# A change to a kernel

A Trainium2 kernel in raw Bass. Each change is traced through the code before it is run; then its result is given, and at the end why.

## The inputs

From the reference program:

~~~python
kernel_name = 'mk_gnn_preln_d4_gnn_r8_101bf7'
~~~

The reference program's inputs, by name, type and shape:

~~~text
x: float32 [12500, 16]
src: int32 [400000]
dst: int32 [400000]
edge_attr_16: float32 [400000, 16]
edge_attr_8: float32 [400000, 8]
edge_type_230: int32 [400000]
node_vec1: float32 [12500, 1]
L0_gnn_rel_weight: float32 [230, 16, 16]
L0_gnn_loop_weight: float32 [16, 16]
L0_gnn_rel_emb: float32 [230, 16]
L1_gnn_W_msg_tp: float32 [16, 8, 16]
L1_gnn_W_msg_lin: float32 [16, 16]
L1_gnn_W_upd_tp: float32 [16, 16, 16]
L1_gnn_W_upd_lin: float32 [16, 16]
L2_gnn_W_gcn: float32 [16, 48]
L2_gnn_W1: float32 [48, 32]
L2_gnn_b1: float32 [32]
L2_gnn_W2: float32 [32, 16]
L2_gnn_b2: float32 [16]
L3_gnn_W1: float32 [16, 256]
L3_gnn_b1: float32 [256]
L3_gnn_W2: float32 [256, 256]
L3_gnn_b2: float32 [256]
L3_gnn_root: float32 [16, 16]
L3_gnn_bias: float32 [16]
L3_gnn_gamma: float32 [16]
L3_gnn_beta: float32 [16]
~~~

## The kernel

This version passes the check below. Parts that the changes do not touch are left out, as marked.

~~~python
from contextlib import ExitStack
import concourse.bass as bass
from concourse import mybir
ALU = mybir.AluOpType
ACT = mybir.ActivationFunctionType
AX = mybir.AxisListType
F32 = mybir.dt.float32
I32 = mybir.dt.int32
BF16 = mybir.dt.bfloat16
MAX = bass.bass_isa.ReduceOp.max
ds = bass.ds
P = 128
N = 12500
E = 400000
D = 16
R = 230
DE = 8
NB = -(-N // P)
NP = NB * P
GB = 7
NG = NB // GB
G = 5
SUP = E // (P * G)
S = 5
TC = S * G
CH = SUP // S
PAIRS = CH // 2
WIN = 128
ACCN = NP + P
VW = 32
LEFT = "hmhmlh"
RIGHT = "hhmmhl"
K6 = 6 * D + 3
HROW = D + 3 * D // 2
TROW = R * D
PIECE = 2 * 368
NPIECE = TROW // PIECE
C = 0.01
SQC = 0.1
EPS = 1e-6
MIN_NORM = 1e-10
BALL_EPS = 1e-5
LN_EPS = 1e-5
NORM_MSG = 1.0 / float((D * DE) ** 0.5)
NORM_UPD = 1.0 / D
NORM_LIN = 0.25
FAST, GENERAL = "sorted", "general"
W_BANK = (2, 3, 5, 2, 3)
W_AGO = (2, 2, 5, 3, 3)
YW = D * DE
ATANH_TERMS = 10
WEIGHT_DMAS = 5 * GB + 2 * GB + 4 + 2 + 5 + 6 + 3 + 1
SEQS = [("loop", NG, GB * D, 2), ("table1", NG, GB * YW, 2), ("msg_lin", NG, GB * D, 2), ("update", NG, GB * 256, 1),
        ("upd_lin", NG, GB * D, 2), ("gcn1", NG, GB * 32, 2), ("gcn2", -(-NB // 4), 4 * D, 2),
        ("bias_w", NG, GB * D, 2), ("root", NG, GB * D, 2)]
SEQ_GROUPS = {n: g for n, g, _, _ in SEQS}
SEQ_COLS = {n: c for n, _, c, _ in SEQS}
SEQ_SLOTS = {n: s for n, _, _, s in SEQS}
SEQ = {n: sum(g for _, g, _, _ in SEQS[:i]) for i, (n, _, _, _) in enumerate(SEQS)}
def gnn_kernel(nc, t, out):
    ctx = ExitStack()
    with ctx:
        def sb(name, shape, dt=F32):
            return ctx.enter_context(nc.sbuf_tensor(name, shape, dt))
        def sem(name):
            return ctx.enter_context(nc.semaphore(name))
        def flat(a):
            return a.rearrange("p b w -> p (b w)")
        msg_tab = nc.dram_tensor("message_table", [NP * R, D], F32)
        y_tab = nc.dram_tensor("layer1_table", [NP + WIN, YW], F32)
        z_tab = nc.dram_tensor("layer2_table", [NP, D], F32)
        h_tab = nc.dram_tensor("layer3_table", [NP, HROW], F32)
        wc_dram = nc.dram_tensor("layer2_weight", [D, 32], F32)
        acc16 = [nc.dram_tensor(f"acc16_{g}", [ACCN, D], F32) for g in range(G)]
        acc32 = [nc.dram_tensor(f"acc32_{g}", [ACCN, VW], F32) for g in range(G)]
        x = sb("x", [P, NB, D])
        h = sb("h", [P, NB, D])
        src = sb("src", [P, SUP, G], I32)
        dst = sb("dst", [P, SUP, G], I32)
        tix = sb("tix", [P, SUP, G], I32)
        rel = sb("rel", [P, SUP, G])
        base_i = sb("base_i", [P, SUP + 3], I32)
        base_p = sb("base_p", [P, SUP])
# ... lines 84 to 91 left out
        part = sb("part", [P, 1])
# ... lines 93 to 96 left out
        fits = sb("fits", [P, 2])
        flag = sb("flag", [P, 1], I32)
# ... lines 99 to 108 left out
        cbd = sb("cbd", [P, GB * 32])
# ... lines 110 to 112 left out
        wc = sb("wc", [D, 32])
# ... lines 114 to 174 left out
        ps = ctx.enter_context(nc.psum_tensor("ps", [P, 8, 512], F32))
        psf = ps[:, :, :].rearrange("p b n -> p (b n)")
        cleared, consts, x_in, weights_in, idx_in, iota_done = (
            sem("cleared"), sem("consts"), sem("x_in"), sem("weights_in"), sem("idx_in"), sem("iota_done"))
        rel_in = sem("rel_in")
        base_asked, base_done = sem("base_asked"), sem("base_done")
        range_ready, range_reduced, flag_ready = sem("range_ready"), sem("range_reduced"), sem("flag_ready")
# ... lines 182 to 190 left out
        wc_done, wc_copied, wc_stored, cbd_in = sem("wc_done"), sem("wc_copied"), sem("wc_stored"), sem("cbd_in")
# ... lines 192 to 210 left out
                def s(name):
                    name = f"L{layer}_{name}"
                    if name not in loop_sems:
                        loop_sems[name] = sem(name)
                    return loop_sems[name]
# ... lines 216 to 246 left out
        def by_tile(a):
            return a.rearrange("(s p g) -> p s g", p=P, g=G)
        def by_tile_rows(a):
            return a.rearrange("(s p g) w -> p s (g w)", p=P, g=G)
        def node_rows(a):
            return a[0:NP, :].rearrange("(p b) w -> p (b w)", p=P)
        def run_chunks(eng, body, peel=False):
            if peel:
                body(0, 0, False)
                body(0, 1, False)
            with eng.Fori(int(peel), PAIRS) as k:
                body(k, 0, False)
                body(k, 1, False)
            body(PAIRS, 0, True)
        def either(eng, layer, fn):
            fit = eng.value_load(flag[0:1, 0:1], min_val=0, max_val=1)
            with eng.If(fit > 0):
                fn(loops[layer, FAST])
            with eng.Else():
                fn(loops[layer, GENERAL])
        def slot_of(par, j):
            return (S * par + j) % 2
        def slot_count(k, par, j):
            return S * k + (S * par + j) // 2 + 1
        def table_piece(par, i):
            q = 2 * ((NPIECE * par + i) % 2)
            return ps[:, q:q + 2, 0:PIECE // 2]
        def ea_blocks(par, first):
            return ea6[:, par, :, 0:4 * D].rearrange("p t (a w) -> p t a w", a=2)[:, :, :, first * D:first * D + D]
        def group_out(name, g):
            n, slots = SEQ_COLS[name], SEQ_SLOTS[name]
            first = 2 * (g % slots)
            banks = max(1, n // 448)
            if banks == 1:
                return ps[:, first, 0:n]
            return ps[:, first:first + banks, 0:448]
        def turn_out(g, cols):
            return ps[0:cols, 6 + g % 2, 0:P]
        block = ctx.enter_context(nc.Block())
        @block.sync
        def _(sp):
# ... lines 288 to 290 left out
            sp.wait_ge(cleared, 1)
            sp.dma_start(flat(x[0:last, :, :]), t["x"][0:full, :].rearrange("(p b) d -> p (b d)", b=NB)).then_inc(x_in, 16)
            sp.dma_start(flat(x[last:last + 1, 0:N - full, :]),
                         flat_x[full * D:N * D].rearrange("(a n) -> a n", a=1)).then_inc(x_in, 16)
            for tile, name in ((dst, "dst"), (src, "src"), (tix, "edge_type_230")):
                sp.dma_start(tile[:, :, :], by_tile(t[name])).then_inc(idx_in, 16)
            sp.dma_start(wt[0:D, :].rearrange("k (r o) -> k r o", o=D),
                         t["L0_gnn_rel_weight"].rearrange("r i o -> i r o")).then_inc(rel_in, 16)
            for q in range(3):
                sp.dma_start(wt[6 * D + q:6 * D + q + 1, :], t["L0_gnn_rel_emb"].rearrange("(a r) o -> a (r o)", a=1)).then_inc(rel_in, 16)
            sp.wait_ge(rel_in, 64)
            for q in range(1, 6):
                sp.dma_start(wt[D * q:D * q + D, :], wt[0:D, :]).then_inc(rel_in, 16)
            for s in t_stored:
                sp.sem_inc(s, 16)
            tdram = msg_tab[:, :].rearrange("(p b r) w -> p b (r w)", p=P, b=NB)
            with sp.Fori(0, NB // 2) as k:
                for par in range(2):
                    b = 2 * k + par
                    sp.wait_ge(t_evA, 3 * b + 4)
                    sp.wait_ge(t_evD, 2 * b + 3)
                    sp.dma_start(tdram[:, ds(b, 1), :], tbuf[:, par:par + 1, :]).then_inc(t_stored[par], 16)
            def edges(L):
                if L.dedupe:
                    sp.wait_ge(acc_cleared, L.layer + 1)
                    for g in range(G):
                        sp.dma_start(L.acc[g][:, :].rearrange("(p n) w -> p (n w)", p=P),
                                     accT[:, 0:ACCN // P * L.width]).then_inc(L.acc_zeroed, 16)
                def load_ea(k, par):
                    c = 2 * k + par
                    sp.wait_ge(L.ea_ready, c + 1)
                    sp.dma_start(ea[:, par, :, :].rearrange("p (s g) w -> p s (g w)", g=G),
                                 by_tile_rows(t["edge_attr_16"])[:, ds(S * c, S), :]).then_inc(L.ea_in[par], 16)
                def body(k, par, last):
                    c = 2 * k + par
                    if L.layer == 1:
                        sp.wait_ge(L.ea_free, c + 1)
                        sp.dma_start(ea8[:, par, :, :].rearrange("p (s g) w -> p s (g w)", g=G),
                                     by_tile_rows(t["edge_attr_8"])[:, ds(S * c, S), :]).then_inc(L.ea_in[par], 16)
                    if L.layer == 3 and not last:
                        load_ea(k + par, 1 - par)
# ... lines 332 to 336 left out
                    for j in range(S):
# ... lines 338 to 341 left out
                        if L.pick:
                            sp.dma_start(drow[:, slot, :], t["dst"][ds(s * P * G, P * G)].partition_broadcast(P))\
                              .then_inc(L.keys_in[slot], 16)
                            sp.wait_ge(L.picked, s + 1)
                            sp.dma_start(ywin[:, slot, :], y_tab[ds(bases[j + 1], WIN), :]).then_inc(L.ywin_in[slot], 16)
                if L.layer == 3:
                    load_ea(0, 0)
                if L.dedupe or L.layer == 3:
                    run_chunks(sp, body)
                if L.dedupe:
                    w = L.width * NB
                    sp.wait_ge(L.loop_done, 1)
                    for g in range(4):
                        sp.dma_start(accT[:, g * w:(g + 1) * w], node_rows(L.acc[g])).then_inc(L.acc_loaded, 16)
                    sp.wait_ge(L.agg_done, 1)
                    sp.dma_start(accT[:, 0:w], node_rows(L.acc[4])).then_inc(L.acc_loaded, 16)
            sp.wait_ge(flag_ready, 1)
            either(sp, 0, edges)
            for g in range(NG):
                sp.wait_ge(product_used, SEQ["table1"] + g + 1)
                sp.dma_start(node_rows(y_tab)[:, g * GB * YW:(g + 1) * GB * YW],
                             gout[:, (g % 2) * GB * YW:(g % 2 + 1) * GB * YW]).then_inc(y_stored[g % 2], 16)
            sp.dma_start(y_tab[NP:NP + WIN, :], ones[:, :]).then_inc(table_stored, 16)
            for s in y_stored:
                sp.wait_ge(s, 16 * (NG // 2))
# ... lines 367 to 380 left out
        def _(pool):
# ... lines 382 to 397 left out
            def before_dma():
                pool.sem_inc(pool_turn, 1)
            def edges(L):
                def gather(k, par):
                    c = 2 * k + par
                    pool.wait_ge(L.idx_staged, c + 1)
                    pool.wait_ge(L.rows_free, c + 1)
                    before_dma()
                    o = rows3 if L.layer == 3 else rows
                    for i in range(TC):
                        pool.indirect_dma_start(o[:, par, i, :], None, L.table[:, :],
                                                bass.IndirectOffsetOnAxis(ap=ibuf[:, par, i:i + 1], axis=0))\
                            .then_inc(L.gathered[par], 16)
                def gather_y(k, par, j):
                    s, slot = S * (2 * k + par) + j, slot_of(par, j)
                    pool.wait_ge(L.idx_staged, 2 * k + par + 1)
                    pool.wait_ge(L.rows_free, s + 1)
                    before_dma()
                    for g in range(G):
                        pool.indirect_dma_start(yrow[:, slot, g, :], None, L.table[:, :],
                                                bass.IndirectOffsetOnAxis(ap=ibuf[:, par, G * j + g:G * j + g + 1], axis=0))\
                            .then_inc(L.gathered[slot], 16)
# ... lines 420 to 435 left out
                def body(k, par, last):
                    if L.layer == 1:
                        for j in range(S):
# ... lines 439 to 441 left out
                            scatter(k, par, j)
                        return
                    if L.window:
                        gather(k, par)
                        return
                    if not last:
                        gather(k + par, 1 - par)
                    for j in range(S):
# ... lines 450 to 462 left out
                if L.dedupe:
                    for g in range(G):
                        pool.wait_ge(L.scattered[g], 16 * SUP)
                    pool.sem_inc(L.loop_done, 1)
            pool.wait_ge(flag_ready, 1)
# ... lines 468 to 470 left out
        def _(act):
            act.wait_ge(cleared, 1)
            small_in = lambda o, i: act.dma_start(o, i).then_inc(weights_in, 16)
            for q, name in enumerate(("L0_gnn_loop_weight", "L1_gnn_W_msg_lin", "L1_gnn_W_upd_lin", None, "L3_gnn_root")):
                w = t["L3_gnn_b2"].rearrange("(i o) -> i o", o=D) if name is None else t[name]
                for b in range(GB):
                    small_in(wbd[D * b:D * b + D, q, D * b:D * b + D], w)
            for b in range(GB):
                small_in(ybd[D * b:D * b + D, YW * b:YW * (b + 1)], t["L1_gnn_W_msg_tp"].rearrange("i j h -> i (j h)"))
                small_in(ubd[D * b:D * b + D, 256 * b:256 * (b + 1)], t["L1_gnn_W_upd_tp"].rearrange("i h k -> i (h k)"))
            for b in range(4):
                small_in(w2bd[32 * b:32 * b + 32, D * b:D * b + D], t["L2_gnn_W2"])
            with nc.allow_non_contiguous_dma(reason="768 numbers, once"):
                small_in(wgT[:, :], t["L2_gnn_W_gcn"].rearrange("i k -> k i"))
            small_in(w1g[:, :], t["L2_gnn_W1"])
            for tile, name in ((b1g, "L2_gnn_b1"), (b2g, "L2_gnn_b2"), (bias3, "L3_gnn_bias"),
                               (gamma3, "L3_gnn_gamma"), (beta3, "L3_gnn_beta")):
                small_in(tile[:, :], t[name].partition_broadcast(P))
            for q in range(6):
                small_in(w1raw[D * q:D * q + D, :], t["L3_gnn_W1"])
            for q in range(3):
                small_in(w1raw[6 * D + q:6 * D + q + 1, :], t["L3_gnn_b1"].rearrange("(a n) -> a n", a=1))
            small_in(w2x[:, :, :], t["L3_gnn_W2"].rearrange("(a k) n -> k a n", a=2))
            act.wait_ge(wc_copied, 1)
            act.dma_start(wc_dram[:, :], wc[:, :]).then_inc(wc_stored, 16)
            act.wait_ge(wc_stored, 16)
            for b in range(GB):
                act.dma_start(cbd[D * b:D * b + D, 32 * b:32 * b + 32], wc_dram[:, :]).then_inc(cbd_in, 16)
            asked = [0]
            def fn(func, o, i, scale=1.0):
                asked[0] += 1
                act.wait_ge(fn_asked, asked[0])
                act.activation(o, i, func, scale=scale).then_inc(fn_done, 1)
            fn(ACT.Sqrt, nv[1][:, :], nv[0][:, :])
            act.sem_inc(t_evA, 1)
            with act.Fori(0, NB // 2) as k:
                for par in range(2):
                    b = 2 * k + par
                    act.wait_ge(t_stored[par], 16 * k + 16)
                    for i in range(0, NPIECE, 2):
                        act.wait_ge(t_prod, NPIECE * b + i + 1)
                        act.activation(tbuf[:, par, i * PIECE:(i + 1) * PIECE].rearrange("p (a n) -> p a n", a=2),
                                       table_piece(par, i), ACT.Copy).then_inc(t_evA, 1)
            def ea_step_h(L, k, par):
                c = 2 * k + par
                act.wait_ge(L.ea_in[par], 16 * (k + 1))
                if not (isinstance(c, int) and c < 2):
                    act.wait_ge(L.ea_turned, S * (c - 1))
                x3 = ea[:, par, :, :]
                act.activation(ea_blocks(par, 0), x3.unsqueeze(2).to_broadcast([P, TC, 2, D]), ACT.Copy)
                act.activation(ea6[:, par, :, 5 * D:6 * D], x3, ACT.Copy)
                act.drain()
                act.sem_inc(L.ea_h, 1)
            def ea_step_m(L, k, par):
                act.wait_ge(L.ea_rest, 2 * (2 * k + par) + 1)
                act.activation(ea_blocks(par, 1), rest[:, :, :].unsqueeze(2).to_broadcast([P, TC, 2, D]), ACT.Copy)
                act.drain()
                act.sem_inc(L.ea_h, 1)
            def ea_step_l(L, k, par):
                act.wait_ge(L.ea_rest, 2 * (2 * k + par) + 2)
                act.activation(ea6[:, par, :, 4 * D:5 * D], rest[:, :, :], ACT.Copy).then_inc(L.ea_ready, 1)
            def edges(L):
# ... lines 533 to 538 left out
                def copy_turned(s, slot):
                    act.wait_ge(L.ea_turned, s + 1)
                    act.activation(eaT[:, slot, :], ps[0:K6, 4, 0:G * P // 2].bitcast(BF16), ACT.Copy)\
                       .then_inc(L.ea_copied, 1)
                if L.in_parts:
                    copy_turned(0, 0)
                def body(k, par, last):
# ... lines 546 to 599 left out
        def _(pe):
# ... lines 601 to 604 left out
            mm.then_inc(base_done, 1)
            pe.wait_ge(weights_in, 16 * WEIGHT_DMAS)
            pe.matmul(ps[0:D, 2, 0:32], wgT[:, :], w1g[:, :], start=True, stop=True).then_inc(wc_done, 1)
            def turn(par, n):
                pe.wait_ge(t_staged, n)
                pe.transpose(ps[0:K6, 6 + par, 0:P // 2].bitcast(BF16), stg[:, par, :], ident_b[:, :]).then_inc(t_turned, 1)
            def column(k, par, last):
                b = 2 * k + par
# ... lines 613 to 633 left out
                def turn(g):
                    a = lhs(g)
                    pe.transpose(turn_out(g, a.shape[1]), a, ident[:, :]).then_inc(turned, 1)
# ... lines 637 to 654 left out
            def group_of(a):
                return lambda g: flat(a[:, GB * g:GB * g + GB, :])
            def edges(L):
# ... lines 658 to 661 left out
                if L.pick:
                    pe.sem_inc(L.picked, 2)
                def window(k, par, j):
                    s, slot = S * (2 * k + par) + j, slot_of(par, j)
                    pe.wait_ge(L.matrix_ready, s + 1)
# ... lines 667 to 690 left out
                def pick(k, par, j):
                    s, slot = S * (2 * k + par) + j, slot_of(par, j)
                    pe.wait_ge(L.pick_ready, s + 1)
                    pe.wait_ge(L.ywin_in[slot], 16 * slot_count(k, par, j))
                    for g in range(G):
                        a = 1024 * slot + YW * g
                        mm = pe.matmul(psf[:, a:a + YW], picks[:, slot, g:G * P:G], ywin[:, slot, :], start=True, stop=True)
                    mm.then_inc(L.picked, 1)
                def turn_ea(k, par, j):
                    if j == 0:
                        pe.wait_ge(L.ea_ready, 2 * k + par + 3)
                    for q in range(G):
                        mm = pe.transpose(ps[0:K6, 4, q * P // 2:(q + 1) * P // 2].bitcast(BF16),
                                          ea6[:, par, G * j + q, :], ident_b[:, :])
                    mm.then_inc(L.ea_turned, 1)
                def hidden(k, par, i):
                    c, j, g = 2 * k + par, i // G, i % G
                    s, slot = S * c + j, slot_of(par, j)
                    if g == 0:
                        if not L.in_parts:
                            turn_ea(k, par, j)
                        pe.wait_ge(L.ea_copied, s + 1)
                    ts = (par + i) % 2
                    for a in range(2):
                        mm = pe.matmul(ps[:, ts, P * a:P * a + P], w1[:, P * a:P * a + P], eaT[:, slot, P * g:P * g + P],
                                       start=True, stop=True)
                    mm.then_inc(L.hid_done, 1)
                def edge_weights(k, par, i):
                    n = TC * (2 * k + par) + i
                    ts = (par + i) % 2
                    pe.wait_ge(L.relu_done, n + 1)
                    pe.wait_ge(L.w_used, n + 6 - W_AGO[i % G])
                    for a in range(2):
                        mm = pe.matmul(ps[:, W_BANK[i % G], 0:256], hid[:, ts, P * a:P * a + P], w2x[:, a, :],
                                       start=(a == 0), stop=(a == 1))
                    mm.then_inc(L.w_done, 1)
# ... lines 727 to 772 left out
                if L.window:
                    pe.wait_ge(L.sums_taken, SUP + 2)
                    for n in range(NB):
                        q, r = n // 14, n % 14
# ... lines 777 to 790 left out
            sequence("upd_lin", group_of(big), wbd[:, 2, :])
            pe.wait_ge(cbd_in, 16 * GB)
            either(pe, 2, edges)
            sequence("gcn1", group_of(big), cbd[:, :])
# ... lines 795 to 802 left out
        def _(dve):
            tt, ts_, stt = dve.tensor_tensor, dve.tensor_scalar, dve.scalar_tensor_tensor
            asked = [0]
            def ask(ins=None):
                dve.drain()
                dve.sem_inc(fn_asked, 1)
                asked[0] += 1
                dve.wait_ge(fn_done, asked[0])
            def total(o, i, op=ALU.add):
                dve.tensor_reduce(o, i, AX.X, op)
            def each(v, d=D):
                return v.unsqueeze(2).to_broadcast([P, v.shape[1], d])
            def squares(o, i):
                tt(agg[:, :, 0:D], i, i, ALU.mult)
                dve.drain()
                total(o, agg[:, :, 0:D])
                dve.drain()
            def layer_norm():
                total(nv[0][:, :], x[:, :, :])
                dve.drain()
                ts_(nv[0][:, :], nv[0][:, :], 1.0 / D, None, ALU.mult)
                dve.drain()
                tt(h[:, :, :], x[:, :, :], each(nv[0][:, :]), ALU.subtract)
                dve.drain()
                squares(nv[0][:, :], h[:, :, :])
                ts_(nv[0][:, :], nv[0][:, :], 1.0 / D, LN_EPS, ALU.mult, ALU.add)
                ask()
                dve.reciprocal(nv[2][:, :], nv[1][:, :])
                dve.drain()
                tt(h[:, :, :], h[:, :, :], each(nv[2][:, :]), ALU.mult)
                dve.drain()
                ts_(h[:, :, :], h[:, :, :], 0.0, None, ALU.max)
                dve.drain()
            def clipped(o, i):
                ts_(o, i, MIN_NORM, None, ALU.max)
            dve.memset(x[:, :, :], 0.0)
            dve.memset(wbd[:, :, :], 0.0)
            for tile in (ybd, ubd, cbd, w2bd):
                dve.memset(tile[:, :], 0.0)
            dve.memset(ea6[:, :, :, :], 1.0)
# ... lines 843 to 846 left out
            dve.tensor_copy(part[:, :], part_i[:, :])
            ts_(junk[:, :], part_i[:, :], float(NP), None, ALU.add)
            ts_(mask[:, :], mask_i[:, :], float(N), None, ALU.is_lt)
            dve.wait_ge(consts, 1)
# ... lines 851 to 854 left out
            for tile, letter, bias_row in ((in_h, "h", 0), (in_m, "m", 1), (in_l, "l", 2)):
# ... lines 856 to 863 left out
                dve.drain()
            def right_parts(o, w, a, b):
                dve.tensor_copy(a, w)
                dve.drain()
                tt(w, w, a, ALU.subtract)
                dve.drain()
                dve.tensor_copy(b, w)
                dve.drain()
                tt(w, w, b, ALU.subtract)
                ts_(o, a, in_h[0:K6, :], None, ALU.mult)
                dve.drain()
                stt(o, b, in_m[0:K6, :], o, ALU.mult, ALU.add)
                dve.drain()
                stt(o, w, in_l[0:K6, :], o, ALU.mult, ALU.add)
                dve.drain()
            def left_parts(x3, rest3, hm, mm_, l, h2):
                twice = [P, x3.shape[1], 2, D]
                dve.tensor_copy(hm, x3.unsqueeze(2).to_broadcast(twice))
                dve.tensor_copy(h2, x3)
                dve.drain()
                tt(rest3, x3, h2, ALU.subtract)
                dve.drain()
                dve.tensor_copy(mm_, rest3.unsqueeze(2).to_broadcast(twice))
                dve.drain()
                tt(rest3, rest3, mm_[:, :, 0, :], ALU.subtract)
                dve.drain()
                dve.tensor_copy(l, rest3)
            dve.wait_ge(idx_in, 48)
            stt(tix[:, :, :], src[:, :, :], float(R), tix[:, :, :], ALU.mult, ALU.add)
            dve.tensor_copy(rel[:, :, :], dst[:, :, :])
            dve.drain()
            dve.sem_inc(base_asked, 1)
            dve.wait_ge(base_done, 1)
            dve.memset(base_i[:, 0:1], 0)
            dve.tensor_copy(base_i[:, 1:SUP + 1], psf[:, 0:SUP])
            ts_(base_p[:, :], psf[:, 0:SUP], part[:, 0:1], None, ALU.add)
            tt(rel[:, :, :], rel[:, :, :], psf[:, 0:SUP].unsqueeze(2).to_broadcast([P, SUP, G]), ALU.subtract)
            dve.drain()
            relf = rel[:, :, :].rearrange("p s g -> p (s g)")
            dve.tensor_reduce(range_in[:, 0:1], relf, AX.X, ALU.min, negate=True)
            dve.tensor_reduce(range_in[:, 1:2], relf, AX.X, ALU.max)
            dve.drain()
            dve.sem_inc(range_ready, 1)
            dve.wait_ge(range_reduced, 1)
            ts_(fits[:, 0:1], range_all[:, 0:1], 0.5, None, ALU.is_lt)
            ts_(fits[:, 1:2], range_all[:, 1:2], WIN - 0.5, None, ALU.is_lt)
            dve.drain()
            tt(flag[:, :], fits[:, 0:1], fits[:, 1:2], ALU.mult)
            dve.drain()
            dve.sem_inc(flag_ready, 1)
            dve.wait_ge(wc_done, 1)
            dve.tensor_copy(wc[:, :], ps[0:D, 2, 0:32]).then_inc(wc_copied, 1)
            dve.wait_ge(x_in, 32)
            layer_norm()
            squares(nv[0][:, :], h[:, :, :])
            clipped(nv[0][:, :], nv[0][:, :])
            dve.drain()
            ts_(nv[0][:, :], nv[0][:, :], C, None, ALU.mult)
            dve.drain()
            ts_(nv[1][:, :], nv[0][:, :], 1.0 / (2 * ATANH_TERMS + 1), 1.0 / (2 * ATANH_TERMS - 1), ALU.mult, ALU.add)
            dve.drain()
            for n in range(ATANH_TERMS - 2, -1, -1):
                tt(nv[1][:, :], nv[1][:, :], nv[0][:, :], ALU.mult)
                dve.drain()
                ts_(nv[1][:, :], nv[1][:, :], 1.0 / (2 * n + 1), None, ALU.add)
                dve.drain()
            tt(htan[:, :, :], h[:, :, :], each(nv[1][:, :]), ALU.mult)
            dve.drain()
            blocks = htan6[:, :, 0:4 * D].rearrange("p b (a w) -> p b a w", a=2)
            dve.memset(htan6[:, :, 6 * D:K6], 1.0)
            left_parts(htan[:, :, :], big[:, :, :], blocks[:, :, :, 0:D], blocks[:, :, :, D:2 * D],
                       htan6[:, :, 4 * D:5 * D], htan6[:, :, 5 * D:6 * D])
            dve.wait_ge(rel_in, 16 * 9)
            right_parts(wt6, wt, accT[0:K6, 0:TROW // 2].bitcast(BF16), accT[0:K6, TROW // 2:TROW].bitcast(BF16))
            dve.wait_ge(weights_in, 16 * WEIGHT_DMAS)
            right_parts(w1[:, :], w1raw[:, :], accT[0:K6, 0:128].bitcast(BF16), accT[0:K6, 128:256].bitcast(BF16))
            def stage(par, b):
                dve.tensor_copy(stg[:, par, :].unsqueeze(1), htan6[:, ds(b, 1), :]).then_inc(t_staged, 1)
                dve.wait_ge(t_turned, b + 1)
                dve.tensor_copy(lt[:, par, :], ps[0:K6, 6 + par, 0:P // 2].bitcast(BF16)).then_inc(t_lhs, 1)
            def column(k, par, last):
                b = 2 * k + par
                if not last:
                    stage(1 - par, b + 1)
                dve.wait_ge(t_stored[par], 16 * k + 16)
                for i in range(1, NPIECE, 2):
                    dve.wait_ge(t_prod, NPIECE * b + i + 1)
                    dve.tensor_copy(tbuf[:, par, i * PIECE:(i + 1) * PIECE].rearrange("p (a n) -> p a n", a=2),
                                    table_piece(par, i)).then_inc(t_evD, 1)
# ... lines 953 to 961 left out
            def edges(L):
                if L.gathers:
                    dve.sem_inc(L.rows_free, 2)
                if L.layer == 1:
                    dve.sem_inc(L.ea_free, 2)
                if L.window:
                    dve.sem_inc(L.sums_taken, 2)
                else:
                    dve.sem_inc(L.keys_free, 2)
                if L.layer == 3:
                    dve.sem_inc(L.w_used, 5)
                def stage_idx(k, par):
                    c = 2 * k + par
                    dve.tensor_copy(ibuf[:, par, :].rearrange("p (s g) -> p s g", g=G),
                                    L.idx[:, ds(S * c, S), :]).then_inc(L.idx_staged, 1)
                def onehots(k, par, j):
                    s, slot = S * (2 * k + par) + j, slot_of(par, j)
                    dve.wait_ge(L.sums_done, s + 1)
                    tt((onehot_b if L.in_parts else onehot)[:, slot, :, :], iota[:, :].unsqueeze(1).to_broadcast([P, G, WIN]),
                       rel[:, ds(s, 1), :].rearrange("p a g -> p (a g)").unsqueeze(2).to_broadcast([P, G, WIN]),
                       ALU.is_equal).then_inc(L.matrix_ready, 1)
                def add_window(k, par, j, base):
                    s, slot = S * (2 * k + par) + j, slot_of(par, j)
                    dve.wait_ge(L.sums_done, s + 3)
                    kk = 3 * VW if L.in_parts else VW
                    o = accT[0:kk, ds(base, WIN)]
                    tt(o, o, ps[0:kk, 6 + slot, 0:WIN], ALU.add)
                    dve.drain()
                    dve.sem_inc(L.sums_taken, 1)
                def compare(k, par, j):
                    s, slot = S * (2 * k + par) + j, slot_of(par, j)
                    dve.wait_ge(L.keys_in[slot], 16 * (2 if L.pick else 1) * slot_count(k, par, j))
                    if L.pick:
                        dve.wait_ge(L.picked, s + 1)
                        ts_(picks[:, slot, :], drow[:, slot, :], base_p[:, ds(s, 1)], None, ALU.is_equal)\
                            .then_inc(L.pick_ready, 1)
                    dve.wait_ge(L.sums_done, s + 1)
# ... lines 999 to 1003 left out
                def key_of(s):
                    return L.key[:, ds(s, 1), :].rearrange("p a g -> p (a g)")
                def place(k, par, j):
                    s, slot = S * (2 * k + par) + j, slot_of(par, j)
                    dve.wait_ge(L.sums_taken, s + 3)
                    dve.wait_ge(L.slot_done, s + 1)
                    n = G * L.step
                    powers = summed[:, slot, D:n:D + 1] if L.layer == 1 else summed[:, slot, n:n + G]
                    ts_(cnt[:, :], powers, pow_i[:, 1:2].bitcast(F32), 2.5, ALU.mult, ALU.is_lt)
                    ts_(keyd[:, :], key_of(s), junk[:, 0:1], None, ALU.subtract)
                    dve.drain()
                    tt(keyd[:, :], cnt[:, :], keyd[:, :], ALU.mult)
                    dve.drain()
                    ts_(idx2[:, slot, :], keyd[:, :], junk[:, 0:1], None, ALU.add)
                    dve.drain()
                    dve.sem_inc(L.idx2_ready, 1)
                def values0(k, par):
# ... lines 1021 to 1027 left out
                    dve.drain()
                    clipped(sv[0][:, :], n2)
                    dve.drain()
                    dve.sem_inc(L.norm_asked, 1)
# ... lines 1032 to 1073 left out
                def values3(k, par, j, between=lambda g: None):
                    s, slot = S * (2 * k + par) + j, slot_of(par, j)
                    for g in range(G):
                        dve.wait_ge(L.w_done, G * s + g + 1)
                        tt(work[:, 256 * g:256 * g + 256].rearrange("p (i o) -> p i o", o=D),
                           ps[:, W_BANK[g], 0:256].rearrange("p (i o) -> p i o", o=D),
                           rows3[:, par, G * j + g, 0:D].unsqueeze(2).to_broadcast([P, D, D]), ALU.mult).then_inc(L.w_used, 1)
                        between(g)
                    dve.drain()
                    products = work[:, :].rearrange("p (g i o) -> p g o i", i=D, o=D)
                    if L.in_parts:
                        total(msg[:, :, :], products)
                        dve.drain()
                        dve.wait_ge(L.sums_done, s + 1)
                        v = [vparts[:, slot, :, q, 0:D] for q in range(3)]
                        dve.tensor_copy(v[0], msg[:, :, :])
                        dve.drain()
                        tt(msg[:, :, :], msg[:, :, :], v[0], ALU.subtract)
                        dve.drain()
                        dve.tensor_copy(v[1], msg[:, :, :])
                        dve.drain()
                        tt(v[2], msg[:, :, :], v[1], ALU.subtract).then_inc(L.vals_ready, 1)
                    else:
                        total(vals[:, par, G * j:G * j + G, 0:D], products)
                        dve.tensor_copy(vals[:, par, G * j:G * j + G, D:2 * D], rows3[:, par, G * j:G * j + G, 0:D])
                        dve.drain()
                        dve.sem_inc(L.vals_ready, 1)
                    if j == S - 1:
                        if L.in_parts:
                            dve.wait_ge(L.x_ready, S * (2 * k + par) + S)
                        dve.sem_inc(L.rows_free, 1)
                def ea_rest_h(k, par):
                    dve.wait_ge(L.ea_h, 2 * (2 * k + par) + 1)
                    tt(rest[:, :, :], ea[:, par, :, :], ea6[:, par, :, 0:D], ALU.subtract).then_inc(L.ea_rest, 1)
                def ea_rest_m(k, par):
                    dve.wait_ge(L.ea_h, 2 * (2 * k + par) + 2)
                    tt(rest[:, :, :], rest[:, :, :], ea6[:, par, :, D:2 * D], ALU.subtract).then_inc(L.ea_rest, 1)
                def body(k, par, last):
                    c = 2 * k + par
                    if L.gathers and not last:
                        stage_idx(k + par, 1 - par)
                    if L.window:
                        _, bases = nc.values_load_multi_w_load_instructions(
                            base_i[0:1, ds(S * c, S + 1)], engines=[dve.engine], min_val=0, max_val=NP)
                    if L.layer == 1:
                        dve.wait_ge(L.ea_in[par], 16 * (k + 1))
                    else:
                        dve.wait_ge(L.gathered[par], 16 * TC * (k + 1))
                    if L.layer == 0:
                        values0(k, par)
                    if L.layer == 2:
                        dve.tensor_copy(vals[:, par, :, 0:D], rows[:, par, :, :])
                        dve.drain()
                        dve.sem_inc(L.vals_ready, S)
                        dve.sem_inc(L.rows_free, 1)
                    for j in range(S if L.in_parts else 0):
                        def between(g):
                            if g == 0:
                                onehots(k, par, j)
                            if g == 3 and j:
                                add_window(k, par, j - 1, bases[j])
                            elif g == 3 and not (isinstance(k, int) and k + par == 0):
                                add_window(k - 1 + par, 1 - par, S - 1, bases[0])
                            if g == 2 and not last and j in (1, 2):
                                (ea_rest_h if j == 1 else ea_rest_m)(k + par, 1 - par)
                        values3(k, par, j, between)
                    if L.in_parts:
                        return
                    for j in range(S):
                        if L.window:
                            onehots(k, par, j)
                        elif L.layer != 1:
                            compare(k, par, j)
                        elif j < S - 1:
                            compare(k, par, j + 1)
                        elif not last:
                            compare(k + par, 1 - par, 0)
                        if L.layer == 1:
                            values1(k, par, j)
                            if j:
                                place(k, par, j - 1)
                            elif not (isinstance(c, int) and c == 0):
                                place(k - 1 + par, 1 - par, S - 1)
                        if L.layer == 3:
                            values3(k, par, j)
                            if not last and j in (1, 2):
                                (ea_rest_h if j == 1 else ea_rest_m)(k + par, 1 - par)
                        if L.dedupe and L.layer != 1:
                            place(k, par, j)
                        if L.window and j:
                            add_window(k, par, j - 1, bases[j])
                    if L.window:
                        add_window(k, par, S - 1, bases[S])
                if L.gathers:
                    stage_idx(0, 0)
                if L.layer == 1:
                    compare(0, 0, 0)
                if L.layer == 3:
                    ea_rest_h(0, 0)
                    ea_rest_m(0, 0)
                run_chunks(dve, body, peel=L.layer == 1 or L.in_parts)
                if L.in_parts:
                    _, bases = nc.values_load_multi_w_load_instructions(
                        base_i[0:1, SUP:SUP + 1], engines=[dve.engine], min_val=0, max_val=NP)
                    add_window(PAIRS, 0, S - 1, bases[0])
                if L.layer == 1:
                    place(PAIRS, 0, S - 1)
                if L.window:
                    for q in range(NB // 14):
                        dve.wait_ge(L.loop_done, q + 1)
                        dve.tensor_copy(flat(agg[:, 14 * q:14 * q + 14, :]), ps[:, q % 2, 0:14 * VW]).then_inc(L.agg_done, 1)
                    dve.drain()
                else:
                    w = L.width * NB
                    o = agg[:, :, 0:L.width]
                    parts = [accT[:, i * w:(i + 1) * w].rearrange("p (b w) -> p b w", b=NB) for i in range(4)]
                    dve.wait_ge(L.acc_loaded, 64)
                    tt(o, parts[0], parts[1], ALU.add)
# ... lines 1192 to 1200 left out
            def begin_edges():
                dve.memset(accT[:, :], 0.0)
                dve.drain()
                dve.sem_inc(acc_cleared, 1)
            def sequence(name, lhs_cols, use):
# ... lines 1206 to 1208 left out
                def copy(g):
                    dve.wait_ge(turned, base + g + 1)
                    dve.tensor_copy(xt[0:lhs_cols(g), g % 2, :], turn_out(g, lhs_cols(g))).then_inc(turn_copied, 1)
# ... lines 1212 to 1219 left out
                dve.drain()
            cols7 = lambda g: GB * D
            def into(tile, scale=1.0, add=None):
                def use(g, o):
                    dest = flat(tile[:, GB * g:GB * g + GB, :])
                    if add is None:
                        ts_(dest, o, scale, None, ALU.mult)
                    else:
                        stt(dest, o, scale, flat(add[:, GB * g:GB * g + GB, :]), ALU.mult, ALU.add)
                return use
            begin_edges()
# ... lines 1231 to 1306 left out
            def to_table(g, o):
                if g >= 2:
                    dve.wait_ge(y_stored[g % 2], 16 * (g // 2))
                dve.tensor_copy(gout[:, (g % 2) * 896:(g % 2 + 1) * 896].rearrange("p (a n) -> p a n", a=2), o)
# ... lines 1311 to 1320 left out
            def update(g, o):
                s = htan[:, GB * g:GB * g + GB, :].rearrange("p b h -> p (b h)")
                w = gout[:, :]
                for q in range(4):
                    tt(w[:, 448 * q:448 * (q + 1)].rearrange("p (a k) -> p a k", k=D),
                       o[:, q, :].rearrange("p (a k) -> p a k", k=D),
                       s[:, 28 * q:28 * (q + 1)].unsqueeze(2).to_broadcast([P, 28, D]), ALU.mult)
                dve.drain()
                total(big[:, GB * g:GB * g + GB, :], w.rearrange("p (b h k) -> p b k h", h=D, k=D))
# ... lines 1330 to 1349 left out
            def relu_bias(g, o):
                hidden = agg[:, GB * g:GB * g + GB, :]
                tt(hidden, o.rearrange("p (b k) -> p b k", b=GB), b1g[:, :].unsqueeze(1).to_broadcast([P, GB, 32]), ALU.add)
                dve.drain()
                ts_(hidden, hidden, 0.0, None, ALU.max)
            sequence("gcn1", cols7, relu_bias)
            def residual(g, o):
                n = min(4, NB - 4 * g)
                tt(htan[:, 4 * g:4 * g + n, :], o[:, 0:n * D].rearrange("p (b k) -> p b k", k=D),
                   b2g[:, :].unsqueeze(1).to_broadcast([P, n, D]), ALU.add)
# ... lines 1360 to 1387 left out
            def batch_sum(n, i):
                tt(htan[:, :, :], i, each(mask[:, :]), ALU.mult)
                dve.drain()
                total(bn[:, 2 * n, :], htan[:, :, :].rearrange("p b d -> p d b"))
                dve.drain()
                dve.sem_inc(bn_asked, 1)
                dve.wait_ge(bn_done, n + 1)
                ts_(bn[:, 1, :], ps[:, n, 0:D], 1.0 / N, None, ALU.mult)
                dve.drain()
            def every(v):
                return v.unsqueeze(1).to_broadcast([P, NB, D])
# ... lines 1399 to 1417 left out
_INS = ["x", "src", "dst", "edge_attr_16", "edge_attr_8", "edge_type_230", "node_vec1",
# ... lines 1419 to 1423 left out
def kernel(**inputs):
# ... lines 1425 to 1430 left out
    for name in _INS:
        a = _np.ascontiguousarray(inputs[name])
        arrays[f"in_{name}"] = a
        args[name] = nc.dram_tensor(f"in_{name}", a.shape, _mybir.dt.from_np(a.dtype), kind="ExternalInput").ap()
    out = nc.dram_tensor("out_x", (N, D), F32, kind="ExternalOutput").ap()
# ... lines 1436 to 1439 left out
~~~

## The check

Each version is built for the chip and then run in the instruction-level simulator with its race detector on. The run must end, and the outputs must be finite and agree with the reference within bounds. A version can fail by a data race, a semaphore race, a deadlock, NaN or inf, wrong values, a read of memory that it has not written, or a refusal by the build. The simulator fills memory that was never written with NaN and refuses most reads of bytes that still belong to an earlier tile.

## Change 1, to the kernel above

~~~diff
--- before.py
+++ after.py
@@ -888,31 +888,6 @@
                 tt(rest3, rest3, mm_[:, :, 0, :], ALU.subtract)
                 dve.drain()
                 dve.tensor_copy(l, rest3)
-            dve.wait_ge(idx_in, 48)
-            stt(tix[:, :, :], src[:, :, :], float(R), tix[:, :, :], ALU.mult, ALU.add)
-            dve.tensor_copy(rel[:, :, :], dst[:, :, :])
-            dve.drain()
-            dve.sem_inc(base_asked, 1)
-            dve.wait_ge(base_done, 1)
-            dve.memset(base_i[:, 0:1], 0)
-            dve.tensor_copy(base_i[:, 1:SUP + 1], psf[:, 0:SUP])
-            ts_(base_p[:, :], psf[:, 0:SUP], part[:, 0:1], None, ALU.add)
-            tt(rel[:, :, :], rel[:, :, :], psf[:, 0:SUP].unsqueeze(2).to_broadcast([P, SUP, G]), ALU.subtract)
-            dve.drain()
-            relf = rel[:, :, :].rearrange("p s g -> p (s g)")
-            dve.tensor_reduce(range_in[:, 0:1], relf, AX.X, ALU.min, negate=True)
-            dve.tensor_reduce(range_in[:, 1:2], relf, AX.X, ALU.max)
-            dve.drain()
-            dve.sem_inc(range_ready, 1)
-            dve.wait_ge(range_reduced, 1)
-            ts_(fits[:, 0:1], range_all[:, 0:1], 0.5, None, ALU.is_lt)
-            ts_(fits[:, 1:2], range_all[:, 1:2], WIN - 0.5, None, ALU.is_lt)
-            dve.drain()
-            tt(flag[:, :], fits[:, 0:1], fits[:, 1:2], ALU.mult)
-            dve.drain()
-            dve.sem_inc(flag_ready, 1)
-            dve.wait_ge(wc_done, 1)
-            dve.tensor_copy(wc[:, :], ps[0:D, 2, 0:32]).then_inc(wc_copied, 1)
             dve.wait_ge(x_in, 32)
             layer_norm()
             squares(nv[0][:, :], h[:, :, :])
@@ -937,6 +912,31 @@
             right_parts(wt6, wt, accT[0:K6, 0:TROW // 2].bitcast(BF16), accT[0:K6, TROW // 2:TROW].bitcast(BF16))
             dve.wait_ge(weights_in, 16 * WEIGHT_DMAS)
             right_parts(w1[:, :], w1raw[:, :], accT[0:K6, 0:128].bitcast(BF16), accT[0:K6, 128:256].bitcast(BF16))
+            dve.wait_ge(idx_in, 48)
+            stt(tix[:, :, :], src[:, :, :], float(R), tix[:, :, :], ALU.mult, ALU.add)
+            dve.tensor_copy(rel[:, :, :], dst[:, :, :])
+            dve.drain()
+            dve.sem_inc(base_asked, 1)
+            dve.wait_ge(base_done, 1)
+            dve.memset(base_i[:, 0:1], 0)
+            dve.tensor_copy(base_i[:, 1:SUP + 1], psf[:, 0:SUP])
+            ts_(base_p[:, :], psf[:, 0:SUP], part[:, 0:1], None, ALU.add)
+            tt(rel[:, :, :], rel[:, :, :], psf[:, 0:SUP].unsqueeze(2).to_broadcast([P, SUP, G]), ALU.subtract)
+            dve.drain()
+            relf = rel[:, :, :].rearrange("p s g -> p (s g)")
+            dve.tensor_reduce(range_in[:, 0:1], relf, AX.X, ALU.min, negate=True)
+            dve.tensor_reduce(range_in[:, 1:2], relf, AX.X, ALU.max)
+            dve.drain()
+            dve.sem_inc(range_ready, 1)
+            dve.wait_ge(range_reduced, 1)
+            ts_(fits[:, 0:1], range_all[:, 0:1], 0.5, None, ALU.is_lt)
+            ts_(fits[:, 1:2], range_all[:, 1:2], WIN - 0.5, None, ALU.is_lt)
+            dve.drain()
+            tt(flag[:, :], fits[:, 0:1], fits[:, 1:2], ALU.mult)
+            dve.drain()
+            dve.sem_inc(flag_ready, 1)
+            dve.wait_ge(wc_done, 1)
+            dve.tensor_copy(wc[:, :], ps[0:D, 2, 0:32]).then_inc(wc_copied, 1)
             def stage(par, b):
                 dve.tensor_copy(stg[:, par, :].unsqueeze(1), htan6[:, ds(b, 1), :]).then_inc(t_staged, 1)
                 dve.wait_ge(t_turned, b + 1)
@@ -980,6 +980,8 @@
                     tt((onehot_b if L.in_parts else onehot)[:, slot, :, :], iota[:, :].unsqueeze(1).to_broadcast([P, G, WIN]),
                        rel[:, ds(s, 1), :].rearrange("p a g -> p (a g)").unsqueeze(2).to_broadcast([P, G, WIN]),
                        ALU.is_equal).then_inc(L.matrix_ready, 1)
+                def base_before(s):
+                    return dve.value_load(base_i[0:1, ds(s, 1)], min_val=0, max_val=NP)
                 def add_window(k, par, j, base):
                     s, slot = S * (2 * k + par) + j, slot_of(par, j)
                     dve.wait_ge(L.sums_done, s + 3)
@@ -1112,7 +1114,7 @@
                     c = 2 * k + par
                     if L.gathers and not last:
                         stage_idx(k + par, 1 - par)
-                    if L.window:
+                    if L.window and not L.in_parts:
                         _, bases = nc.values_load_multi_w_load_instructions(
                             base_i[0:1, ds(S * c, S + 1)], engines=[dve.engine], min_val=0, max_val=NP)
                     if L.layer == 1:
@@ -1131,9 +1133,9 @@
                             if g == 0:
                                 onehots(k, par, j)
                             if g == 3 and j:
-                                add_window(k, par, j - 1, bases[j])
+                                add_window(k, par, j - 1, base_before(S * c + j))
                             elif g == 3 and not (isinstance(k, int) and k + par == 0):
-                                add_window(k - 1 + par, 1 - par, S - 1, bases[0])
+                                add_window(k - 1 + par, 1 - par, S - 1, base_before(S * c))
                             if g == 2 and not last and j in (1, 2):
                                 (ea_rest_h if j == 1 else ea_rest_m)(k + par, 1 - par)
                         values3(k, par, j, between)
@@ -1173,9 +1175,7 @@
                     ea_rest_m(0, 0)
                 run_chunks(dve, body, peel=L.layer == 1 or L.in_parts)
                 if L.in_parts:
-                    _, bases = nc.values_load_multi_w_load_instructions(
-                        base_i[0:1, SUP:SUP + 1], engines=[dve.engine], min_val=0, max_val=NP)
-                    add_window(PAIRS, 0, S - 1, bases[0])
+                    add_window(PAIRS, 0, S - 1, base_before(SUP))
                 if L.layer == 1:
                     place(PAIRS, 0, S - 1)
                 if L.window:
~~~

### Trace

1. The diff, in order.
 - Hunk 1 removes a block from DVE, ahead of `dve.wait_ge(x_in, 32)`. The block does the `idx_in` wait, `tix`, `rel`, the `base_asked`/`base_done` exchange, `base_i`, `base_p`, the range reduction, `flag`, `flag_ready`, the `wc_done` wait and the copy to `wc` with `wc_copied`. It reads PSUM banks 0, 1 and 2.
 - Hunk 2 puts the same lines back after `right_parts(w1[:, :], ...)`, just before `stage` is defined.
 - Hunk 3 adds `base_before(s)`, a DVE `value_load` of `base_i[0:1, s]`.
 - Hunk 4 skips the bulk load of bases when `L.in_parts`.
 - Hunk 5 passes `base_before(S * c + j)` and `base_before(S * c)` to `add_window`.
 - Hunk 6 uses `base_before(SUP)` for the tail.

2. Data of the moved block. `SUP` = 400000 / 640 = 625, so `psf[:, 0:SUP]` covers bank 0 and 113 columns of bank 1. `wc` comes from bank 2, columns 0:32. The lines now ahead of the block are `layer_norm`, `squares`, the series, `left_parts` and two `right_parts`. They write `nv`, `h`, `agg`, `htan`, `htan6`, `big`, `wt6`, `w1` and `accT`. None writes `src`, `dst`, `tix`, `rel`, `base_i`, `part` or PSUM. Do they need anything from the block? `layer_norm` reads `x`, guarded by `x_in`; `right_parts` reads `wt`, guarded by `rel_in`, and `w1raw`, guarded by `weights_in`. No data value from the block is read early.

3. Increments that travel with the block: `base_asked`, `range_ready`, `flag_ready`, `wc_copied`. Each needs its waiters checked against what DVE now does first.
 - `flag_ready`: SP waits after its message-table loop, and Pool before its edges. SP reaches that wait only after issuing the `x_in`, `idx_in` and `rel_in` DMAs, so those loads do not depend on it.
 - `base_asked`: its waiter is in the omitted PE lines 601 to 604, before `mm.then_inc(base_done, 1)`. PE stalling there delays `wc_done`. DVE needs nothing from PE until the block itself, so this alone makes no cycle.
 - `range_ready`: the waiter is in omitted Pool lines, not guessed at.

4. `wc_copied`: the waiter is ACT. After the small loads ACT runs `act.wait_ge(wc_copied, 1)`, then the store of `wc`, then `act.wait_ge(wc_stored, 16)`, then the `cbd` loads. Only after that comes `fn(ACT.Sqrt, nv[1][:, :], nv[0][:, :])`, whose activation raises `fn_done`. Does DVE now need `fn_done` before it raises `wc_copied`?

5. DVE by hand. It passes the memsets and constants, then `x_in` at 32, then enters `layer_norm`. The mean, subtraction and squares run. Next `ask()` drains, raises `fn_asked` to 1, sets `asked[0]` to 1 and runs `dve.wait_ge(fn_done, 1)`. At this point `wc_copied` is 0, because `dve.tensor_copy(wc[:, :], ps[0:D, 2, 0:32]).then_inc(wc_copied, 1)` now sits after `layer_norm`, the series, `rel_in`, `weights_in` and both `right_parts`.

6. ACT by hand. It issues all `weights_in` DMAs and stops at `wc_copied >= 1`. The Sqrt is behind that wait in the same instruction stream, so `fn_done` stays at 0. DVE holds at `fn_done >= 1`; ACT holds at `wc_copied >= 1`. Could another engine supply either count? The printed increment of `wc_copied` is this DVE copy alone, and `fn_done` is raised only inside ACT's `fn`. Each engine has its own in-order stream of waits (the Trainium skill's overview: engines synchronize only through semaphores), so neither passes. In the old order the copy and its increment preceded `layer_norm`, and ACT reached the Sqrt. The cycle is closed on every schedule.

7. PE meanwhile waits on the base request that DVE has not made, SP waits for the table evictions `t_evA`/`t_evD`, and Pool waits for `flag_ready`. None frees the pair.

8. The remaining hunks. For the peeled chunk 0, `base_before(S * c + j)` with `j` = 1 reads index 1, the former `bases[1]`. Chunk 1, `j` = 0 reads index 5, the former `bases[0]` of that chunk. In a middle chunk c = 60, `j` = 4 reads index 304. The tail reads `base_i` index 625, written by `base_i[:, 1:SUP + 1]`, inside the `SUP + 3` columns. Was `base_i` written before those loads? The `tensor_copy` is followed by `dve.drain()` on DVE well before any edge loop. The non-parts window path keeps its bulk load, so `bases` is still defined where it is used. The accesses are in bounds and hold the same values.

9. Weighing. The value loads close cleanly. The moved `wc_copied` increment forms a DVE/ACT cycle met at the first `ask()`, early and independent of timing. No earlier race or refusal appears in the printed lines. The forecast is a hang, with DVE on `fn_done` and ACT on `wc_copied`.

Verdict before the run: it deadlocks (chance of passing: 2 in 100).

### Result

The version deadlocked.

~~~text
DeadlockException: Deadlock detected!
simulate(): machine quiescent with 21 timeline(s) still parked — deadlock:
  Core 0: DVE waits for ACT, ACT waits for DVE.
  The program has branches, so an instruction said to be still to come may never run.
  Core 0: DVE is stuck at I-13741 (Reciprocal, kernel.py:830): fn_done (Sem113) is 0 and must be >= 1. ACT I-7658 (Activation, kernel.py:503) would add 1, but comes 9 instructions after I-7648, where ACT is stuck; 10 more instructions would add to it.
  Core 0: ACT is stuck at I-7648 (DMACopy, kernel.py:495): wc_copied (Sem133) is 0 and must be >= 1. DVE I-13857 (TensorCopy, kernel.py:939) would add 1, but comes 107 instructions after I-13741, where DVE is stuck.
  Core 0: PE is stuck at I-9154 (Matmult, kernel.py:604): base_asked (Sem107) is 0 and must be >= 1. DVE I-13837 (Drain, just before kernel.py:921) would add 1, but comes 93
~~~

## Trying a fix

Steps 4 to 6 found it: DVE at `Reciprocal` needs `fn_done` >= 1; ACT needs `wc_copied` >= 1. `wc_done` follows `base_asked` on PE, so hoisting only the copy would hang. The repair tried here is to run ACT's first Sqrt before its `wc_copied` wait.

~~~diff
--- before.py
+++ after.py
@@ -492,9 +492,4 @@
                 small_in(w1raw[6 * D + q:6 * D + q + 1, :], t["L3_gnn_b1"].rearrange("(a n) -> a n", a=1))
             small_in(w2x[:, :, :], t["L3_gnn_W2"].rearrange("(a k) n -> k a n", a=2))
-            act.wait_ge(wc_copied, 1)
-            act.dma_start(wc_dram[:, :], wc[:, :]).then_inc(wc_stored, 16)
-            act.wait_ge(wc_stored, 16)
-            for b in range(GB):
-                act.dma_start(cbd[D * b:D * b + D, 32 * b:32 * b + 32], wc_dram[:, :]).then_inc(cbd_in, 16)
             asked = [0]
             def fn(func, o, i, scale=1.0):
@@ -503,4 +498,9 @@
                 act.activation(o, i, func, scale=scale).then_inc(fn_done, 1)
             fn(ACT.Sqrt, nv[1][:, :], nv[0][:, :])
+            act.wait_ge(wc_copied, 1)
+            act.dma_start(wc_dram[:, :], wc[:, :]).then_inc(wc_stored, 16)
+            act.wait_ge(wc_stored, 16)
+            for b in range(GB):
+                act.dma_start(cbd[D * b:D * b + D, 32 * b:32 * b + 32], wc_dram[:, :]).then_inc(cbd_in, 16)
             act.sem_inc(t_evA, 1)
             with act.Fori(0, NB // 2) as k:
~~~

ACT answers the first `ask()` after issuing every weight load, so DVE reaches the moved block. PE then gets `base_asked`, supplies `wc_done`, and `wc_copied` frees ACT before the table loop. No count changes, and `cbd` still loads after `wc_stored`. The remaining risk is a dependency in the left-out PE or Pool lines, or a hidden fault in the per-window value loads; both look unlikely. Chance of passing: 88 in 100.

The patched version passed the check.

The run confirms that the cycle is gone and that the moved block and the `base_before` loads pass together in the simulator; it was not run on a chip. The patch cures the fault and keeps every hunk of the change. It gives up only having the `wc` store and the `cbd` loads ahead of the Sqrt in ACT's stream. No hunk was tested alone.

## Why change 1 failed

The rule is from the Trainium skill's overview: each engine has its own instruction stream and synchronizes through semaphores, so an increment that stands behind a wait cannot come until that wait is met. Two waits that each stand ahead of the only increment the other needs are therefore never met. In the passing kernel the `wc` copy preceded `layer_norm`, and ACT's wait depended on nothing behind it. The skill's hang-debugging page lists unsatisfiable semaphore waits as a cause of hangs, so a chip would hang as well; not run.

The trace in hindsight. The forecast was right, and steps 4 to 6 decided it. "The printed increment of `wc_copied` is this DVE copy alone" holds, and the message offers no other. One side statement is incomplete and one is likely off, and neither touches the verdict. Step 2's list of what is written leaves out `wt` and `w1raw`, which `right_parts` subtracts from in place; the block uses neither. Step 7 has Pool waiting for `flag_ready`, but DVE raises that only after `range_reduced`, so if the `range_ready` waiter is on Pool, as step 3 says, Pool likely stops there first. Step 2's 113 columns of bank 1 (625 − 512) and step 8's indices 1, 5, 304 and 625 recount correctly. Step 3 placed the waiter of `base_asked` in PE's omitted lines, and the message bears that out. It left the waiter of `range_ready` unexamined; the pass of the patched version shows that this exchange completes in its new place. The patched version keeps the new `base_before` loads, which supports step 8's closing of them.

To carry over. When a block that raises a semaphore is moved later on one engine, list each engine that waits on it and check whether anything behind that wait, in that engine's stream, is needed by the moving engine, directly or through another engine, before the block's new place.
